# A change to a kernel

A Trainium2 kernel in raw Bass. Each change is traced through the code before it is run; then its result is given, and at the end why.

## The inputs

From the reference program:

~~~python
kernel_name = 'mk_xattn_seq_d1_seqx_r4_342eec'
_drawn_inputs = setup_inputs
def setup_inputs(seed: int=0):
    np.random.seed(seed)
    _w = jnp.asarray
    def _rec_inputs():
        import jax
        import jax.numpy as jnp
        _rk = jax.random.key(seed)
        x = 7.22e-05 + 1 * jax.random.normal(jax.random.fold_in(_rk, 1), (2, 512, 256), jnp.float32)
        _lenS = 512 - jax.random.randint(jax.random.fold_in(_rk, 7), (2,), 0, max(1, 512 // 4) + 1, jnp.int32)
        _lenS2 = 1024 - jax.random.randint(jax.random.fold_in(_rk, 8), (2,), 0, max(1, 1024 // 4) + 1, jnp.int32)
        _ctx_1024P = jax.random.normal(jax.random.fold_in(_rk, 11), (2, 16, 256), jnp.float32)
        _ctx_1024c = jax.random.dirichlet(jax.random.fold_in(_rk, 511), 0.3 * jnp.ones((16,), jnp.float32), (2, 1024))
        _ctx_1024t = jnp.einsum('bsk,bkd->bsd', _ctx_1024c, _ctx_1024P)
        _ctx_1024t = _ctx_1024t * jax.lax.rsqrt(jnp.mean(jnp.square(_ctx_1024t)) + 1e-12) * 0.953939
        ctx_1024 = 4.13588e-05 + 0.999923 * (_ctx_1024t + 0.3 * jax.random.normal(jax.random.fold_in(_rk, 611), (2, 1024, 256), jnp.float32))
        return (x, ctx_1024)
    x, ctx_1024 = _rec_inputs()
    def _L0_xattn_setup():
        import jax, jax.numpy as jnp
        import numpy as np
        N_HEAD, M_DIM, K_DIM, V_DIM = (16, 256, 64, 64)
        LN_EPS = 1e-05
        key = jax.random.key(seed)
        ks = jax.random.split(key, 10)
        B, L = (4, 512)
        q = jax.random.normal(ks[0], (B, L, M_DIM), dtype=jnp.float32)
        k = jax.random.normal(ks[1], (B, L, M_DIM), dtype=jnp.float32)
        v = jax.random.normal(ks[2], (B, L, M_DIM), dtype=jnp.float32)
        s = 1.0 / np.sqrt(M_DIM)
        W_qs = jax.random.normal(ks[3], (M_DIM, N_HEAD * K_DIM), dtype=jnp.float32) * s
        W_ks = jax.random.normal(ks[4], (M_DIM, N_HEAD * K_DIM), dtype=jnp.float32) * s
        W_vs = jax.random.normal(ks[5], (M_DIM, N_HEAD * V_DIM), dtype=jnp.float32) * s
        fc_w = jax.random.normal(ks[6], (N_HEAD * V_DIM, M_DIM), dtype=jnp.float32) * (1.0 / np.sqrt(N_HEAD * V_DIM))
        fc_b = jnp.zeros((M_DIM,), dtype=jnp.float32)
        ln_g = jnp.ones((M_DIM,), dtype=jnp.float32)
        ln_b = jnp.zeros((M_DIM,), dtype=jnp.float32)
        return {'q': q, 'k': k, 'v': v, 'W_qs': W_qs, 'W_ks': W_ks, 'W_vs': W_vs, 'fc_w': fc_w, 'fc_b': fc_b, 'ln_g': ln_g, 'ln_b': ln_b}
    _L0_xattn_all = _L0_xattn_setup()
    _L0_xattn_in = {k: v for k, v in _L0_xattn_all.items() if k in ('W_qs', 'W_ks', 'W_vs', 'fc_w', 'fc_b', 'ln_g', 'ln_b')}
    del _L0_xattn_all
    return {'x': x, 'ctx_1024': ctx_1024, 'L0_xattn_W_qs': _L0_xattn_in['W_qs'], 'L0_xattn_W_ks': _L0_xattn_in['W_ks'], 'L0_xattn_W_vs': _L0_xattn_in['W_vs'], 'L0_xattn_fc_w': _L0_xattn_in['fc_w'], 'L0_xattn_fc_b': _L0_xattn_in['fc_b'], 'L0_xattn_ln_g': _L0_xattn_in['ln_g'], 'L0_xattn_ln_b': _L0_xattn_in['ln_b']}
def setup_inputs(seed=0):
    import zlib
    import numpy as np
    out = dict(_drawn_inputs(seed))
    spreads = {'L0_xattn_fc_b': (0.0, 0.1), 'L0_xattn_ln_g': (1.0, 0.2), 'L0_xattn_ln_b': (0.0, 0.1)}
    factors = {}
    for name, (base, spread) in spreads.items():
        noise = np.random.default_rng([zlib.crc32(name.encode()), seed]).standard_normal(out[name].shape)
        drawn = base * np.exp(spread * noise) if base else spread * noise
        out[name] = jnp.asarray(drawn.astype(out[name].dtype))
    for name, factor in factors.items():
        out[name] = (out[name] * factor).astype(out[name].dtype)
    return out
~~~

## The kernel

This version passes the check below. Parts that the changes do not touch are left out, as marked.

~~~python
import concourse.bass as bass
from concourse import mybir
from contextlib import ExitStack
F32 = mybir.dt.float32
F32R = mybir.dt.float32r
ALU = mybir.AluOpType
ACT = mybir.ActivationFunctionType
AX = mybir.AxisListType
P = 128
B, LQ, LK, D = 2, 512, 1024, 256
HEADS, DH = 16, 64
CC = D // P
PAIRS = HEADS // 2
PHASES = B * PAIRS
QT = LQ // P
KT = LK // P
RUNS = KT // 2
SWEEPS = 2 * QT
FIRST = SWEEPS
BLOCK = 32
GROUPS = PHASES // 2
SCALE = float(DH) ** -0.5
EPS = 1e-5
PRODUCTS = ((0, 0), (0, 1), (1, 0))
TURNS = CC + 2 * CC
LEFT, RIGHT, EXTRA, SINGLE, HEADS = (1, 0), (1, 2), (0, 1), (2,), (3,)
LAST = PHASES - 1
PENULT = LAST - 1
BEGUN = (0, 1, KT * PENULT + 2, KT * PENULT + 3) + tuple(range(KT * LAST, KT * PHASES))
ROWS = {0: 0, PENULT: 1, LAST: 2}
def seeds_before(c):
    return sum(i not in BEGUN for i in range(c + 1))
def prepares(n):
    return n + 2 if n + 2 < PHASES else None
def values_of(n):
    return n // 2 + 1 if n // 2 + 1 < GROUPS else None
def turned_in(n, block):
    if block == 0:
        return {1: 0, 2: 2, 3: 3, 4: 4, 5: 5}.get(n)
    return 1 if n == 1 and block == 1 else None
def extra_sweeps(n):
    return {0: (2, 1, 1), 1: (0, 1, 0)}.get(n, (0, 0, 0))
def sweep_plan():
    plan, at = {}, FIRST
    for n in range(PHASES):
        between = dict(zip((0, 1, 3), extra_sweeps(n)))
        for r in range(RUNS):
            first = 1 if n == 0 and r == 0 else 0
            for name, count in ((("left", r), 1 - first), (("right", r), 1), (("extra", r), between.get(r, 0))):
                plan[(n, *name)] = [i for i in range(at, at + count) if i < SWEEPS * PHASES]
                at += count
    return plan
SWEEP_PLAN = sweep_plan()
# ... lines 54 to 60 left out
        def swept(place, r, banks, n=n):
            return [(("sweep", s), banks) for s in SWEEP_PLAN[n, place, r]]
# ... lines 63 to 92 left out
ORDER = uses_in_order()
PLACE = dict(ORDER)
USE = {key: i for i, key in enumerate(key for key, _ in ORDER if key[0] != "sweep")}
def uses_before():
    holder, before = {}, {}
    for key, banks in ORDER:
        before[key] = sorted({holder[i] for i in banks if i in holder})
        holder.update((i, (key, at)) for at, i in enumerate(banks))
    return before
BEFORE = uses_before()
def build(nc, x, ctx_in, W_qs, W_ks, W_vs, fc_w, fc_b, ln_g, ln_b, out):
    stack = ExitStack()
    with stack:
        def sb(name, shape, dt=F32):
            return stack.enter_context(nc.sbuf_tensor(name, shape, dt))
        def pb(name, width=512):
            return stack.enter_context(nc.psum_tensor(name, [P, width], F32))
        def sem(name):
            return stack.enter_context(nc.semaphore(name))
# ... lines 112 to 119 left out
        wo = [[sb(f"wo{s}_{part}", [P, D], F32R) for part in ("hi", "lo")] for s in range(2)]
        fcb_row, g_row, b_row = (sb(s, [P, D]) for s in ("fcb_row", "g_row", "b_row"))
        q = [[sb(f"q{s}_{part}", [P, LQ], F32R) for part in ("hi", "lo")] for s in range(3)]
        k = [[sb(f"k{s}_{part}", [P, LK], F32R) for part in ("hi", "lo")] for s in range(3)]
# ... lines 124 to 146 left out
        stats = sb("stats", [P, B * QT, 6])
        meanvar = sb("meanvar", [P, B * QT, 2])
        rstd = sb("rstd", [P, B * QT])
        st = [pb(f"st{i}", 1024) for i in range(2)]
        heads = pb("heads")
        aux = pb("aux", 3 * 512)
        def st_bank(i, head):
            return st[i][:, head * 512:(head + 1) * 512]
        def bank(key):
            at = PLACE[key]
            if at == HEADS:
                return heads
            return aux[:, at[0] * 512:(at[0] + 1) * 512]
        def sweep_bank(s, head):
            if s < FIRST:
                return st_bank(s % 2, head)
            at = PLACE["sweep", s][head]
            return aux[:, at * 512:(at + 1) * 512]
        def last_rows(t):
            return st_bank(t // 2, t % 2)
        x_in = [sem(f"x_in{b}") for b in range(B)]
        ctx_loaded = [sem(f"ctx_loaded{i}") for i in range(2 * B)]
        fcb_in, wqk_in, wv_in, wo_in, gb_in, stored = (
            sem(s) for s in ("fcb_in", "wqk_in", "wv_in", "wo_in", "gb_in", "stored"))
        consts_zero, consts = sem("consts_zero"), sem("consts")
        ones_set = sem("ones_set")
        neg_zero, wide_done = sem("neg_zero"), sem("wide_done")
        y_init = sem("y_init")
        wqk_hi, wqk_split = sem("wqk_hi"), sem("wqk_split")
        wv_hi, wv_split = sem("wv_hi"), sem("wv_split")
        wo_hi, wo_split = sem("wo_hi"), sem("wo_split")
        aux_done = sem("aux_done")
        turned_hi, turned_lo = sem("turned_hi"), sem("turned_lo")
        qk_hi, qk_lo = sem("qk_hi"), sem("qk_lo")
        v_kept = sem("v_kept")
        sweep_done, piece_done = sem("sweep_done"), sem("piece_done")
        neg_turned = sem("neg_turned")
        neg_done, negrow_done = sem("neg_done"), sem("negrow_done")
        max_stored, seed_in, seeded = sem("max_stored"), sem("seed_in"), sem("seeded")
        st_done, exp_done = sem("st_done"), sem("exp_done")
        ksum_done, ksum_last = sem("ksum_done"), sem("ksum_last")
        heads_done, heads_kept, den_kept = sem("heads_done"), sem("heads_kept"), sem("den_kept")
        den_blocks, few_done = sem("den_blocks"), sem("few_done")
        recip_done, norm_done, norm_last = sem("recip_done"), sem("norm_done"), sem("norm_last")
        o_hi, o_lo = sem("o_hi"), sem("o_lo")
        y_done = sem("y_done")
        stats_done, var_done = sem("stats_done"), sem("var_done")
        var_eps, rstd_done = sem("var_eps"), sem("rstd_done")
        centred, ln_done = sem("centred"), sem("ln_done")
        scaled_first, gained_first, ln_first = sem("scaled_first"), sem("gained_first"), sem("ln_first")
        ADDS = KT - 1
        def summed(c):
            n, kt = divmod(c, KT)
            return (ksum_last, ADDS * (n - PENULT) + max(kt, 1)) if n >= PENULT else (ksum_done, ADDS * n + max(kt, 1))
        def emptied(key, at=0):
            kind, n = key[0], key[1]
            return {
                "turn": lambda: (turned_lo, TURNS * n + key[2] + 1),
                "q": lambda: (qk_lo, 3 * n + 1),
                "k": lambda: (qk_lo, 3 * n + 2 + key[2]),
                "v": lambda: (v_kept, QT * n + key[2] + 1),
                "den": lambda: (den_kept, n + 1),
                "out": lambda: (y_done, 2 * n + key[2] + 1),
                "max": lambda: (negrow_done, ROWS[n] + 1),
                "sweep": lambda: (piece_done, 2 * n + 1 + at),
            }[kind]()
        maxima = [nc.dram_tensor(f"maxima{i}", (BLOCK * P,), F32, kind="Internal").ap() for i in range(2)]
        block = stack.enter_context(nc.Block())
        @block.sync
        def _(eng):
            def load_wqk(n):
                at = n % PAIRS * P
                for i, src in enumerate((W_qs, W_ks)):
                    eng.dma_start(wqk_raw[:, i, :, :], src.rearrange("(c p) n -> p c n", p=P)
                                  [:, :, at:at + P]).then_inc(wqk_in, 16)
            def load_wv(g):
                at = g % (GROUPS // B) * 2 * P
                eng.dma_start(wv_raw[:, :, :], W_vs.rearrange("(c p) n -> p c n", p=P)
                              [:, :, at:at + 2 * P]).then_inc(wv_in, 16)
            def load_wo(n):
                at = n % PAIRS * P
                eng.dma_start(wo_raw[:, :], fc_w[at:at + P, :]).then_inc(wo_in, 16)
            def load_x(b):
                eng.dma_start(y[:, b * QT:(b + 1) * QT, :],
                              x[b].rearrange("(p t) d -> p t d", t=QT)).then_inc(x_in[b], 16)
            def load_ctx(b, half):
                t = half * KT // 2
                eng.dma_start(ctx_raw[:, b * KT + t:b * KT + t + KT // 2, :],
                              ctx_in[b].rearrange("(p t) d -> p t d", t=KT)[:, t:t + KT // 2, :]) \
                    .then_inc(ctx_loaded[2 * b + half], 16)
            def row(tile, src):
                return eng.dma_start(tile[:, :], src.rearrange("(a n) -> a n", a=1).broadcast_to([P, D]))
            def spread_max(n):
                eng.wait_ge(neg_turned, n + 1)
                eng.dma_start(maxima[n % 2].rearrange("(j b q) -> b j q", j=BLOCK, b=P // BLOCK),
                              negmax_turned[n % 2][:, :]).then_inc(max_stored, 16)
                eng.wait_ge(max_stored, 16 * (n + 1))
                eng.dma_start(seed[n % 2][:, :, :].rearrange("p h q -> p (h q)"),
                              maxima[n % 2][0:2 * LQ].rearrange("(a n) -> a n", a=1).broadcast_to([P, 2 * LQ])) \
                    .then_inc(seed_in, 16)
# ... lines 247 to 251 left out
            load_wqk(1)
            row(fcb_row, fc_b).then_inc(fcb_in, 16)
            load_wo(0)
            eng.wait_ge(wqk_split, 2)
            load_wqk(2)
            load_x(1)
            load_ctx(1, 0)
            load_ctx(1, 1)
            row(g_row, ln_g).then_inc(gb_in, 16)
            row(b_row, ln_b).then_inc(gb_in, 16)
            spread_max(0)
            for n in range(PHASES):
                if n % 2 == 0 and n // 2 + 1 < GROUPS:
                    eng.wait_ge(wv_split, n // 2 + 1)
                    load_wv(n // 2 + 1)
                if n + 3 < PHASES:
                    eng.wait_ge(wqk_split, n + 3)
                    load_wqk(n + 3)
                if n + 1 < LAST:
                    spread_max(n + 1)
                if n:
                    eng.wait_ge(wo_split, n)
                    load_wo(n)
            out_tiles = [out[b].rearrange("(p t) d -> p t d", t=QT) for b in range(B)]
            eng.wait_ge(ln_first, QT)
            eng.dma_start(out_tiles[0], y[:, 0:QT, :]).then_inc(stored, 16)
            for t in range(QT):
                eng.wait_ge(ln_done, t + 1)
                eng.dma_start(out_tiles[1][:, t, :], y[:, QT + t, :]).then_inc(stored, 16)
            eng.wait_ge(stored, 16 * (1 + QT))
        @block.gpsimd
        def _(eng):
            eng.memset(ident[:, :], 0.0).then_inc(consts_zero, 1)
            eng.wait_ge(consts_zero, 1)
            eng.affine_select(out=ident[:, :], in_=ident[:, :], compare_op=ALU.not_equal, fill=1.0, base=0,
                              pattern=[[-1, P]], channel_multiplier=1).then_inc(consts, 1)
            eng.memset(eps[:, :], EPS)
            eng.memset(power[:, :], -0.5)
            def split_wqk(n):
                eng.wait_ge(wqk_in, 32 * (n + 1))
                hi, lo = wqk[n % 2]
                eng.tensor_copy(hi[:, :, :, :], wqk_raw[:, :, :, :]).then_inc(wqk_hi, 1)
                eng.wait_ge(wqk_hi, n + 1)
                eng.tensor_tensor(lo[:, :, :, :], wqk_raw[:, :, :, :], hi[:, :, :, :].bitcast(F32),
                                  ALU.subtract).then_inc(wqk_split, 1)
            def split_wv(g):
                eng.wait_ge(wv_in, 16 * (g + 1))
                eng.tensor_copy(wv[0][:, :, :], wv_raw[:, :, :]).then_inc(wv_hi, 1)
                eng.wait_ge(wv_hi, g + 1)
                eng.tensor_tensor(wv[1][:, :, :], wv_raw[:, :, :], wv[0][:, :, :].bitcast(F32),
                                  ALU.subtract).then_inc(wv_split, 1)
            def split_wo(n):
                eng.wait_ge(wo_in, 16 * (n + 1))
                if n >= 2:
                    eng.wait_ge(aux_done, USE["out", n - 2, 1] + 1)
                hi, lo = wo[n % 2]
                eng.tensor_copy(hi[:, :], wo_raw[:, :]).then_inc(wo_hi, 1)
                eng.wait_ge(wo_hi, n + 1)
                eng.tensor_tensor(lo[:, :], wo_raw[:, :], hi[:, :].bitcast(F32),
                                  ALU.subtract).then_inc(wo_split, 1)
            def start_y(b):
                eng.wait_ge(aux_done, USE["turn", b, CC - 1] + 1)
                tiles = y[:, b * QT:(b + 1) * QT, :]
                bias = fcb_row[:, :].rearrange("p (o d) -> p o d", o=1).broadcast_to([P, QT, D])
                eng.tensor_tensor(tiles, tiles, bias, ALU.add).then_inc(y_init, 1)
            def add_chunk(n, kt):
                c = KT * n + kt
                eng.wait_ge(exp_done, c + 1)
                if kt == 1 and n >= 2:
                    eng.wait_ge(aux_done, USE["den", n - 2] + 1)
                if kt > 1:
                    eng.wait_ge(ksum_done, ADDS * n + kt - 1)
                left = probs[(c - 1) % 4] if kt == 1 else ksum[n % 2]
                eng.tensor_tensor(ksum[n % 2][:, :, :], left[:, :, :], probs[c % 4][:, :, :],
                                  ALU.add).then_inc(ksum_done, 1)
            def normalise(n):
                eng.wait_ge(heads_kept, n + 1)
                eng.wait_ge(recip_done, n + 1)
                eng.tensor_tensor(o_norm[:, :], o_raw[n % 2][:, :], recip[:, :], ALU.mult).then_inc(norm_done, 1)
            def heads_lo(n):
                eng.wait_ge(o_hi, n + 1)
                hi, lo = o_part[n % 2]
                eng.tensor_tensor(lo[:, :], o_norm[:, :], hi[:, :].bitcast(F32),
                                  ALU.subtract).then_inc(o_lo, 1)
            def deviation(t):
                eng.wait_ge(var_done, t + 1)
                eng.tensor_tensor(rstd[:, t:t + 1], meanvar[:, t, 1:2], eps[:, :], ALU.add).then_inc(var_eps, 1)
                eng.wait_ge(var_eps, t + 1)
                eng.tensor_tensor(rstd[:, t:t + 1], rstd[:, t:t + 1], power[:, :], ALU.pow).then_inc(rstd_done, 1)
            def scale_first(t):
                if t == 0:
                    eng.wait_ge(gb_in, 32)
                eng.tensor_scalar(y[:, t, :], y[:, t, :], meanvar[:, t, 0:1], rstd[:, t:t + 1],
                                  ALU.subtract, ALU.mult).then_inc(scaled_first, 1)
                eng.wait_ge(scaled_first, t + 1)
                eng.tensor_tensor(y[:, t, :], y[:, t, :], g_row[:, :], ALU.mult).then_inc(gained_first, 1)
                eng.wait_ge(gained_first, t + 1)
                eng.tensor_tensor(y[:, t, :], y[:, t, :], b_row[:, :], ALU.add).then_inc(ln_first, 1)
            def heads_lo_last(t):
                tokens = slice(t * P, (t + 1) * P)
                eng.wait_ge(o_hi, LAST + t + 1)
                hi, lo = o_part[LAST % 2]
                eng.tensor_tensor(lo[:, tokens], o_norm[:, tokens], hi[:, tokens].bitcast(F32),
                                  ALU.subtract).then_inc(o_lo, 1)
            split_wqk(0)
            eng.wait_ge(consts, 1)
            eng.tensor_tensor(mask[:, :, :],
                              ident[:, 0:QT].rearrange("p (q o) -> p q o", o=1).broadcast_to([P, QT, P]),
                              ident[:, DH:DH + QT].rearrange("p (q o) -> p q o", o=1).broadcast_to([P, QT, P]),
                              ALU.add).then_inc(consts, 1)
            split_wv(0)
            split_wqk(1)
            eng.wait_ge(fcb_in, 16)
            start_y(0)
            eng.wait_ge(aux_done, USE["k", 0, 1] + 1)
            split_wqk(2)
            for n in range(PHASES):
                if n >= 2:
                    normalise(n - 2)
                if n == PENULT:
                    scale_first(0)
                    scale_first(1)
                if n % 2 == 0 and n // 2 + 1 < GROUPS:
                    eng.wait_ge(aux_done, USE["v", n // 2, QT - 1] + 1)
                    split_wv(n // 2 + 1)
                if n < PENULT:
                    add_chunk(n, 1)
                if n + 3 < PHASES:
                    eng.wait_ge(aux_done, USE["k", n + 1, 1] + 1)
                    split_wqk(n + 3)
                if n < PENULT:
                    add_chunk(n, 2)
                    add_chunk(n, 3)
                if n >= 2:
                    heads_lo(n - 2)
                if n:
                    split_wo(n - 1)
                if n == PENULT:
                    scale_first(2)
                    scale_first(3)
                if n == 2:
                    start_y(1)
                if n < PENULT:
                    for kt in range(4, KT):
                        add_chunk(n, kt)
                if n in (PAIRS + 2, PAIRS + 3):
                    deviation(2 * (n - PAIRS - 2))
                    deviation(2 * (n - PAIRS - 2) + 1)
            normalise(LAST - 1)
            heads_lo(LAST - 1)
            split_wo(LAST)
            for t in range(QT):
                heads_lo_last(t)
            for t in range(QT, B * QT):
                deviation(t)
        @block.tensor
        def _(eng):
            def take(key):
                for other, at in BEFORE[key]:
                    eng.wait_ge(*emptied(other, at))
                return bank(key)
            def turn(b, g):
                to = take(("turn", b, g))
                if g < CC:
                    src, tile0, c = y, b * QT, g
                    eng.wait_ge(x_in[b], 16)
                else:
                    half, c = divmod(g - CC, CC)
                    src, tile0 = ctx_raw, b * KT + half * KT // 2
                    eng.wait_ge(ctx_loaded[2 * b + half], 16)
                for i in range(4):
                    last = nc.tensor.transpose(to[:, i * P:(i + 1) * P], src[:, tile0 + i, c * P:(c + 1) * P],
                                               ident[:, :])
                last.then_inc(aux_done, 1)
            def project(key, which, acts, at):
                to = take(key)
                n = key[1]
                for i, (a, b) in enumerate(PRODUCTS):
                    for c in range(CC):
                        last = nc.tensor.matmul(to[:, :], wqk[n % 2][a][:, which, c, :], acts[b][:, c, at:at + 512],
                                                start=(i == 0 and c == 0),
                                                stop=(i == len(PRODUCTS) - 1 and c == CC - 1))
                last.then_inc(aux_done, 1)
            def project_q(n):
                eng.wait_ge(wqk_split, n + 1)
                eng.wait_ge(turned_lo, TURNS * (n // PAIRS) + CC)
                project(("q", n), 0, xT, n // PAIRS * LQ)
            def project_k(n, half):
                eng.wait_ge(turned_lo, TURNS * (n // PAIRS) + CC + CC * (half + 1))
                project(("k", n, half), 1, cT, n // PAIRS * LK + half * 512)
            def project_v(g, j, tiles=(0, 1)):
                key = ("v", g, j)
                to = take(key) if 0 in tiles else bank(key)
                b = g // (GROUPS // B)
                if j == 0:
                    eng.wait_ge(turned_lo, TURNS * (b + 1))
                    eng.wait_ge(wv_split, g + 1)
                for t in tiles:
                    at = b * LK + (2 * j + t) * P
                    for i, (wp, ap) in enumerate(PRODUCTS):
                        for c in range(CC):
                            last = nc.tensor.matmul(to[:, t * 2 * P:(t + 1) * 2 * P], cT[ap][:, c, at:at + P],
                                                    wv[wp][:, c, :], start=(i == 0 and c == 0),
                                                    stop=(i == len(PRODUCTS) - 1 and c == CC - 1))
                if 1 in tiles:
                    last.then_inc(aux_done, 1)
            def sweep(s):
                n, i = divmod(s, SWEEPS)
# ... lines 460 to 464 left out
                if s >= FIRST:
                    take(("sweep", s))
                elif s >= 2:
                    eng.wait_ge(piece_done, 2 * (s - 1))
                qh, kh = q[n % 3][0], k[n % 3][0]
                for head in range(2):
                    rows = slice(head * DH, (head + 1) * DH)
                    last = nc.tensor.matmul(sweep_bank(s, head), qh[rows, qt * P:(qt + 1) * P],
                                            kh[rows, half * 512:(half + 1) * 512], start=True, stop=True)
                last.then_inc(sweep_done, 1)
            def max_rows(n):
                to = take(("max", n))
                eng.wait_ge(wide_done, ROWS[n] + 1)
                nc.tensor.transpose(to[:, 0:P], negmax_wide[:, :], ident[:, :]).then_inc(aux_done, 1)
            def begin_scores(c):
                if c == 0:
                    eng.wait_ge(piece_done, 2 * FIRST)
                    eng.wait_ge(ones_set, 2)
                    eng.wait_ge(negrow_done, 1)
                elif c == KT * PENULT + 2:
                    eng.wait_ge(negrow_done, 2)
                elif c == KT * LAST:
                    eng.wait_ge(negrow_done, 3)
                if c >= 2:
                    eng.wait_ge(exp_done, c - 1)
                for head in range(2):
                    rows = slice(head * DH, (head + 1) * DH)
                    nc.tensor.matmul(st_bank(c % 2, head), ones_r[rows, :],
                                     negrow[rows, :, :].rearrange("p t c -> p (t c)"),
                                     start=True, stop=False, skip_group_check=True)
            def scores(c):
# ... lines 496 to 498 left out
                if c in BEGUN:
                    begin_scores(c)
                else:
                    eng.wait_ge(seeded, seeds_before(c))
                (qh, ql), (kh, kl) = q[n % 3], k[n % 3]
                keys = slice(kt * P, (kt + 1) * P)
                for left, right in ((kh, qh), (kl, qh), (kh, ql)):
                    for head in range(2):
                        rows = slice(head * DH, (head + 1) * DH)
                        last = nc.tensor.matmul(st_bank(c % 2, head), left[rows, keys], right[rows, :],
                                                start=False, stop=left is kh and right is ql, skip_group_check=True)
# ... lines 510 to 525 left out
            def denominators(n):
                to = take(("den", n))
                eng.wait_ge(*summed(KT * n + KT - 1))
                for head in range(2):
                    last = nc.tensor.matmul(to[head * DH:(head + 1) * DH, :], ones[:, :], ksum[n % 2][:, head, :],
                                            start=True, stop=True)
                last.then_inc(aux_done, 1)
            def begin_last_rows(t):
                if t == 0:
                    eng.wait_ge(exp_done, KT * PHASES)
                    eng.wait_ge(o_lo, LAST)
                    eng.wait_ge(wo_split, LAST)
                eng.wait_ge(y_done, 2 * (LAST - 2) + t // 2 + 1)
                for i, (a, b) in enumerate(PRODUCTS):
                    nc.tensor.matmul(last_rows(t)[:, 0:D], o_part[(LAST - 1) % 2][a][:, t * P:(t + 1) * P],
                                     wo[(LAST - 1) % 2][b][:, :], start=(i == 0), stop=False, skip_group_check=True)
                nc.tensor.matmul(last_rows(t)[:, 0:D], ident[:, :], y[:, QT + t, :], start=False, stop=False,
                                 skip_group_check=True)
            def add_last_heads(t):
                if t == 0:
                    eng.wait_ge(wo_split, PHASES)
                eng.wait_ge(o_lo, LAST + t + 1)
                for i, (a, b) in enumerate(PRODUCTS):
                    last = nc.tensor.matmul(last_rows(t)[:, 0:D], o_part[LAST % 2][a][:, t * P:(t + 1) * P],
                                            wo[LAST % 2][b][:, :], start=False, stop=(i == len(PRODUCTS) - 1),
                                            skip_group_check=True)
                last.then_inc(aux_done, 1)
            def project_out(n, half):
                to = take(("out", n, half))
                if half == 0:
                    eng.wait_ge(o_lo, n + 1)
                    eng.wait_ge(wo_split, n + 1)
                for t in range(2):
                    tokens = slice((2 * half + t) * P, (2 * half + t + 1) * P)
                    for i, (a, b) in enumerate(PRODUCTS):
                        last = nc.tensor.matmul(to[:, t * D:(t + 1) * D], o_part[n % 2][a][:, tokens], wo[n % 2][b][:, :],
                                                start=(i == 0), stop=(i == len(PRODUCTS) - 1))
                last.then_inc(aux_done, 1)
            eng.wait_ge(consts, 1)
            for g in range(QT):
# ... lines 566 to 578 left out
            def run(n, r):
                c = KT * n + 2 * r
                for s in SWEEP_PLAN[n, "left", r]:
                    sweep(s)
                scores(c)
                scores(c + 1)
                for s in SWEEP_PLAN[n, "right", r]:
                    sweep(s)
            def half_values(n, r):
                first = KT * n + (r // 2) * 4
                times_v(first)
                times_v(first + 1)
                for s in SWEEP_PLAN[n, "extra", r]:
                    sweep(s)
                times_v(first + 2)
                times_v(first + 3)
            def two_values(n, kt):
                times_v(KT * n + kt)
                times_v(KT * n + kt + 1)
# ... lines 598 to 655 left out
        def _(eng):
            def turn_hi(b, g):
                key = ("turn", b, g)
                eng.wait_ge(aux_done, USE[key] + 1)
                if g < CC:
                    to = xT[0][:, g, b * LQ:(b + 1) * LQ]
                else:
                    half, c = divmod(g - CC, CC)
                    to = cT[0][:, c, b * LK + half * 512:b * LK + (half + 1) * 512]
                nc.scalar.activation(to, bank(key)[:, :], ACT.Copy).then_inc(turned_hi, 1)
            def q_hi(n):
                eng.wait_ge(aux_done, USE["q", n] + 1)
                nc.scalar.activation(q[n % 3][0][:, :], bank(("q", n))[:, :], ACT.Copy, scale=SCALE).then_inc(qk_hi, 1)
            def k_hi(n, half):
                key = ("k", n, half)
                eng.wait_ge(aux_done, USE[key] + 1)
                nc.scalar.activation(k[n % 3][0][:, half * 512:(half + 1) * 512], bank(key)[:, :], ACT.Copy) \
                    .then_inc(qk_hi, 1)
            def keep_v(g, j):
                key = ("v", g, j)
                eng.wait_ge(aux_done, USE[key] + 1)
                nc.scalar.activation(v[g % 2][:, 2 * j:2 * j + 2, :],
                                     bank(key)[:, :].rearrange("p (t n) -> p t n", t=2), ACT.Copy).then_inc(v_kept, 1)
            def keep_heads(n):
                eng.wait_ge(heads_done, n + 1)
                if n >= 2:
                    eng.wait_ge(norm_done, n - 1)
                nc.scalar.activation(o_raw[n % 2][:, :], heads[:, :], ACT.Copy).then_inc(heads_kept, 1)
            def keep_denominators(n):
                eng.wait_ge(aux_done, USE["den", n] + 1)
                if n:
                    eng.wait_ge(den_blocks, n)
                nc.scalar.activation(den[:, :], bank(("den", n))[:, :], ACT.Copy).then_inc(den_kept, 1)
            def heads_hi(n):
                eng.wait_ge(norm_done, n + 1)
                nc.scalar.activation(o_part[n % 2][0][:, :], o_norm[:, :], ACT.Copy).then_inc(o_hi, 1)
            def heads_hi_last(t):
                tokens = slice(t * P, (t + 1) * P)
                eng.wait_ge(norm_last, t + 1)
                nc.scalar.activation(o_part[LAST % 2][0][:, tokens], o_norm[:, tokens], ACT.Copy).then_inc(o_hi, 1)
            def exps(c):
                if c >= 4:
                    eng.wait_ge(*summed(c - 4))
                eng.wait_ge(st_done, c + 1)
                nc.scalar.activation(probs[c % 4][:, :, :], st[c % 2][:, :].rearrange("p (h q) -> p h q", h=2),
                                     ACT.Exp).then_inc(exp_done, 1)
            def seed_scores(c):
                n, kt = divmod(c, KT)
                if n >= PHASES or c in BEGUN:
                    return
                if kt == 0 or c == 2:
                    eng.wait_ge(seed_in, 16 * (n + 1))
                eng.wait_ge(exp_done, c - 1)
                nc.scalar.activation(st[c % 2][:, :].rearrange("p (h q) -> p h q", h=2), seed[n % 2][:, :, :],
                                     ACT.Copy).then_inc(seeded, 1)
            eng.dma_start(y[:, 0:QT, :], x[0].rearrange("(p t) d -> p t d", t=QT)).then_inc(x_in[0], 16)
            eng.dma_start(ctx_raw[:, 0:QT, :], ctx_in[0].rearrange("(p t) d -> p t d", t=KT)[:, 0:QT, :]) \
# ... lines 713 to 744 left out
                seed_scores(c + 4)
                seed_scores(c + 5)
                if n >= 2:
                    heads_hi(n - 2)
                if n:
                    keep_denominators(n - 1)
                exps(c + 4)
                exps(c + 5)
                if values_of(n):
                    keep_v(values_of(n), 2 * (n % 2))
                if turned_in(n, 1) is not None:
                    turn_hi(1, turned_in(n, 1))
                seed_scores(c + 6)
                seed_scores(c + 7)
                if values_of(n):
                    keep_v(values_of(n), 2 * (n % 2) + 1)
                exps(c + 6)
                exps(c + 7)
                seed_scores(c + 8)
                seed_scores(c + 9)
                if n == LAST:
                    heads_hi(n - 1)
            for t in range(QT):
                heads_hi_last(t)
        @block.vector
        def _(eng):
            nc.vector.memset(ones[:, :], 1.0).then_inc(ones_set, 1)
            nc.vector.memset(negmax_wide[:, :], 0.0).then_inc(neg_zero, 1)
            nc.vector.memset(negmax[:, :].bitcast(F32), 0.0).then_inc(neg_zero, 1)
            nc.vector.memset(ones_r[:, :].bitcast(F32), 1.0).then_inc(ones_set, 1)
            def turn_lo(b, g):
                key = ("turn", b, g)
                if g < CC:
                    hi, lo = (part[:, g, b * LQ:(b + 1) * LQ] for part in xT)
                else:
                    half, c = divmod(g - CC, CC)
                    hi, lo = (part[:, c, b * LK + half * 512:b * LK + (half + 1) * 512] for part in cT)
                eng.wait_ge(turned_hi, TURNS * b + g + 1)
                nc.vector.tensor_tensor(lo, bank(key)[:, :], hi.bitcast(F32), ALU.subtract).then_inc(turned_lo, 1)
            def q_lo(n):
                eng.wait_ge(qk_hi, 3 * n + 1)
                hi, lo = q[n % 3]
                nc.vector.scalar_tensor_tensor(lo[:, :], bank(("q", n))[:, :], SCALE, hi[:, :].bitcast(F32),
                                               ALU.mult, ALU.subtract).then_inc(qk_lo, 1)
            def k_lo(n, half):
                eng.wait_ge(qk_hi, 3 * n + 2 + half)
                hi, lo = (part[:, half * 512:(half + 1) * 512] for part in k[n % 3])
                nc.vector.tensor_tensor(lo, bank(("k", n, half))[:, :], hi.bitcast(F32), ALU.subtract) \
                    .then_inc(qk_lo, 1)
            def pieces(s):
# ... lines 795 to 803 left out
                if s < FIRST:
                    both = st[s % 2][:, :]
                else:
                    at = PLACE["sweep", s][0]
                    both = aux[:, at * 512:(at + 2) * 512]
                nc.vector.tensor_reduce(piece[n % 2][:, half, :, qt], both.rearrange("p (h k) -> p h k", h=2),
                                        AX.X, ALU.max, negate=True).then_inc(piece_done, 2)
            def piece_of_head(s, head):
                n, i = divmod(s, SWEEPS)
                half, qt = divmod(i, QT)
                eng.wait_ge(sweep_done, s + 1)
                nc.vector.tensor_reduce(piece[n % 2][:, half, head:head + 1, qt], sweep_bank(s, head),
                                        AX.X, ALU.max, negate=True).then_inc(piece_done, 1)
            def join_max(n):
                eng.wait_ge(piece_done, 2 * SWEEPS * (n + 1))
                if n == 0:
                    eng.wait_ge(neg_zero, 2)
                else:
                    eng.wait_ge(neg_turned, n)
                nc.vector.tensor_reduce(negmax[:, 0:2 * QT].rearrange("p (h c) -> p h c", h=2),
                                        piece[n % 2][:, :, :, :].rearrange("p f h t -> p h t f"),
                                        AX.X, ALU.min).then_inc(neg_done, 1)
            def turn_max(n):
                eng.wait_ge(neg_done, n + 1)
                if n >= 2:
                    eng.wait_ge(max_stored, 16 * (n - 1))
                nc.vector.transpose(negmax_turned[n % 2][:, :], negmax[:, :].bitcast(F32)).then_inc(neg_turned, 1)
            def widen_max(n):
                eng.wait_ge(neg_done, n + 1)
                if n == PENULT:
                    eng.wait_ge(aux_done, USE["max", 0] + 1)
                elif n:
                    eng.wait_ge(aux_done, USE["max", n - 1] + 1)
                nc.vector.tensor_copy(negmax_wide[:, :].rearrange("p (h c) -> p h c", h=2)[:, :, 0:QT],
                                      negmax[:, 0:2 * QT].bitcast(F32).rearrange("p (h c) -> p h c", h=2)) \
                    .then_inc(wide_done, 1)
            def mask_max(n):
                eng.wait_ge(aux_done, USE["max", n] + 1)
                if n == LAST:
                    eng.wait_ge(st_done, KT * PENULT + 4)
                elif n:
                    eng.wait_ge(st_done, 2)
                else:
                    eng.wait_ge(consts, 2)
                rows = bank(("max", n))[:, 0:P].rearrange("p (o c) -> p o c", o=1).broadcast_to([P, QT, P])
                nc.vector.tensor_tensor(negrow[:, :, :], rows, mask[:, :, :], ALU.mult).then_inc(negrow_done, 1)
            def reciprocals(n):
                if n == LAST:
                    eng.wait_ge(aux_done, USE["den", n] + 1)
                    src = bank(("den", n))
                else:
                    eng.wait_ge(den_kept, n + 1)
                    src = den
# ... lines 857 to 866 left out
            def normalise_last(t):
                tokens = slice(t * P, (t + 1) * P)
                if t == 0:
                    eng.wait_ge(heads_done, PHASES)
                    eng.wait_ge(recip_done, PHASES)
                    eng.wait_ge(o_lo, LAST)
                nc.vector.tensor_tensor(o_norm[:, tokens], heads[:, tokens], recip[:, tokens],
                                        ALU.mult).then_inc(norm_last, 1)
            def add_chunk(n, kt):
                c = KT * n + kt
                eng.wait_ge(exp_done, c + 1)
                if kt == 1:
                    eng.wait_ge(aux_done, USE["den", n - 2] + 1)
                if kt > 1:
                    eng.wait_ge(ksum_last, ADDS * (n - PENULT) + kt - 1)
                left = probs[(c - 1) % 4] if kt == 1 else ksum[n % 2]
                nc.vector.tensor_tensor(ksum[n % 2][:, :, :], left[:, :, :], probs[c % 4][:, :, :],
                                        ALU.add).then_inc(ksum_last, 1)
            def add_y(n, half):
                key = ("out", n, half)
                b = n // PAIRS
                eng.wait_ge(aux_done, USE[key] + 1)
                if n % PAIRS == 0:
                    eng.wait_ge(y_init, b + 1)
                else:
                    eng.wait_ge(y_done, 2 * (n - 1) + half + 1)
                tiles = y[:, b * QT + 2 * half:b * QT + 2 * half + 2, :]
                nc.vector.tensor_tensor(tiles, bank(key)[:, :].rearrange("p (t d) -> p t d", d=D), tiles,
                                        ALU.add).then_inc(y_done, 1)
            def row_statistics(t):
                if t >= QT:
                    eng.wait_ge(aux_done, USE["row", t - QT] + 1)
                rows = y[:, t, :] if t < QT else last_rows(t - QT)[:, 0:D]
                nc.vector.bn_stats(stats[:, t, :], rows).then_inc(stats_done, 1)
            def row_moments(t):
                eng.wait_ge(stats_done, t + 1)
                nc.vector.bn_aggr(meanvar[:, t, :], stats[:, t, :]).then_inc(var_done, 1)
            def centre(t):
                if t == QT:
                    eng.wait_ge(gb_in, 32)
                eng.wait_ge(var_done, t + 1)
                nc.vector.scalar_tensor_tensor(y[:, t, :], last_rows(t - QT)[:, 0:D], meanvar[:, t, 0:1], g_row[:, :],
                                               ALU.subtract, ALU.mult).then_inc(centred, 1)
            def scale_rows(t):
                eng.wait_ge(rstd_done, t + 1)
                eng.wait_ge(centred, t - QT + 1)
                nc.vector.scalar_tensor_tensor(y[:, t, :], y[:, t, :], rstd[:, t:t + 1], b_row[:, :],
                                               ALU.mult, ALU.add).then_inc(ln_done, 1)
            for g in range(TURNS):
                turn_lo(0, g)
            q_lo(0)
            k_lo(0, 0)
            pieces(0)
            pieces(1)
            k_lo(0, 1)
            for s in range(2, FIRST):
                pieces(s)
            join_max(0)
            turn_max(0)
            widen_max(0)
            mask_max(0)
            q_lo(1)
            k_lo(1, 0)
            for n in range(PHASES):
                s = {at[1:]: sweeps for at, sweeps in SWEEP_PLAN.items() if at[0] == n}
                def swept(*places):
                    for place, r in places:
                        for i in s[place, r]:
                            pieces(i)
                def adds(first, count):
                    if n >= PENULT:
                        for kt in range(first, first + count):
                            add_chunk(n, kt)
                swept(("left", 0), ("right", 0))
# ... lines 941 to 944 left out
                if n == 0:
# ... lines 946 to 949 left out
                    pieces(s["extra", 0][1])
                elif prepares(n):
                    q_lo(n + 2)
                    if turned_in(n, 0) is not None:
# ... lines 954 to 981 left out
                    join_max(1)
                    turn_max(1)
                if n:
                    reciprocals(n - 1)
                adds(4, 2)
                if turned_in(n, 1) is not None:
                    turn_lo(1, turned_in(n, 1))
                if n >= 2 and n < LAST:
                    add_y(n - 2, 0)
                    add_y(n - 2, 1)
                if n == PENULT:
                    mask_max(LAST)
                swept(("left", 3), ("right", 3))
                adds(6, 2)
                if n == LAST:
                    add_y(n - 2, 0)
                    add_y(n - 2, 1)
                swept(("extra", 3))
            reciprocals(LAST)
            for t in range(QT):
                normalise_last(t)
            for t in range(QT):
                row_statistics(QT + t)
                row_moments(QT + t)
                centre(QT + t)
                if t:
                    scale_rows(QT + t - 1)
            scale_rows(B * QT - 1)
_INS = ['x', 'ctx_1024', 'L0_xattn_W_qs', 'L0_xattn_W_ks', 'L0_xattn_W_vs', 'L0_xattn_fc_w', 'L0_xattn_fc_b',
        'L0_xattn_ln_g', 'L0_xattn_ln_b']
def kernel(**inputs):
    import numpy as _np
    import concourse.bacc as _bacc
    from concourse import mybir as _mybir
    from concourse.bass_utils import run_bass_kernel_spmd as _run
    nc = _bacc.Bacc("TRN2", target_bir_lowering=False, num_devices=1)
    arrays, args = {}, []
    for name in _INS:
        a = _np.ascontiguousarray(inputs[name])
        arrays[f"in_{name}"] = a
        args.append(nc.dram_tensor(f"in_{name}", a.shape, _mybir.dt.from_np(a.dtype), kind="ExternalInput").ap())
    args.append(nc.dram_tensor("out_0", (B, LQ, D), _mybir.dt.float32, kind="ExternalOutput").ap())
    build(nc, *args)
    r = _run(nc, [arrays], core_ids=[0])
    return r.results[0]["out_0"]
~~~

## The check

Each version is built for the chip and then run in the instruction-level simulator with its race detector on. The run must end, and the outputs must be finite and agree with the reference within bounds. A version can fail by a data race, a semaphore race, a deadlock, NaN or inf, wrong values, a read of memory that it has not written, or a refusal by the build. The simulator fills memory that was never written with NaN and refuses most reads of bytes that still belong to an earlier tile.

## Change 1, to the kernel above

~~~diff
--- before.py
+++ after.py
@@ -193,6 +193,7 @@
         stats_done, var_done = sem("stats_done"), sem("var_done")
         var_eps, rstd_done = sem("var_eps"), sem("rstd_done")
         centred, ln_done = sem("centred"), sem("ln_done")
+        rows_kept, ln_second = sem("rows_kept"), sem("ln_second")
         scaled_first, gained_first, ln_first = sem("scaled_first"), sem("gained_first"), sem("ln_first")
         ADDS = KT - 1
         def summed(c):
@@ -275,8 +276,8 @@
             out_tiles = [out[b].rearrange("(p t) d -> p t d", t=QT) for b in range(B)]
             eng.wait_ge(ln_first, QT)
             eng.dma_start(out_tiles[0], y[:, 0:QT, :]).then_inc(stored, 16)
-            for t in range(QT):
-                eng.wait_ge(ln_done, t + 1)
+            for t, (finished, count) in enumerate(((ln_done, 1), (ln_second, 1), (ln_done, 2), (ln_done, 3))):
+                eng.wait_ge(finished, count)
                 eng.dma_start(out_tiles[1][:, t, :], y[:, QT + t, :]).then_inc(stored, 16)
             eng.wait_ge(stored, 16 * (1 + QT))
         @block.gpsimd
@@ -347,6 +348,14 @@
                 eng.tensor_tensor(y[:, t, :], y[:, t, :], g_row[:, :], ALU.mult).then_inc(gained_first, 1)
                 eng.wait_ge(gained_first, t + 1)
                 eng.tensor_tensor(y[:, t, :], y[:, t, :], b_row[:, :], ALU.add).then_inc(ln_first, 1)
+            def finish_rows(t):
+                eng.wait_ge(rows_kept, 1)
+                eng.tensor_scalar(y[:, t, :], y[:, t, :], meanvar[:, t, 0:1], rstd[:, t:t + 1],
+                                  ALU.subtract, ALU.mult).then_inc(scaled_first, 1)
+                eng.wait_ge(scaled_first, QT + 1)
+                eng.tensor_tensor(y[:, t, :], y[:, t, :], g_row[:, :], ALU.mult).then_inc(gained_first, 1)
+                eng.wait_ge(gained_first, QT + 1)
+                eng.tensor_tensor(y[:, t, :], y[:, t, :], b_row[:, :], ALU.add).then_inc(ln_second, 1)
             def heads_lo_last(t):
                 tokens = slice(t * P, (t + 1) * P)
                 eng.wait_ge(o_hi, LAST + t + 1)
@@ -402,8 +411,11 @@
             split_wo(LAST)
             for t in range(QT):
                 heads_lo_last(t)
-            for t in range(QT, B * QT):
-                deviation(t)
+            deviation(QT)
+            deviation(QT + 1)
+            finish_rows(QT + 1)
+            deviation(QT + 2)
+            deviation(QT + 3)
         @block.tensor
         def _(eng):
             def take(key):
@@ -766,6 +778,8 @@
                     heads_hi(n - 1)
             for t in range(QT):
                 heads_hi_last(t)
+            eng.wait_ge(aux_done, USE["row", 1] + 1)
+            nc.scalar.activation(y[:, QT + 1, :], last_rows(1)[:, 0:D], ACT.Copy).then_inc(rows_kept, 1)
         @block.vector
         def _(eng):
             nc.vector.memset(ones[:, :], 1.0).then_inc(ones_set, 1)
@@ -894,9 +908,11 @@
                 nc.vector.tensor_tensor(tiles, bank(key)[:, :].rearrange("p (t d) -> p t d", d=D), tiles,
                                         ALU.add).then_inc(y_done, 1)
             def row_statistics(t):
-                if t >= QT:
+                if t == QT + 1:
+                    eng.wait_ge(rows_kept, 1)
+                elif t >= QT:
                     eng.wait_ge(aux_done, USE["row", t - QT] + 1)
-                rows = y[:, t, :] if t < QT else last_rows(t - QT)[:, 0:D]
+                rows = y[:, t, :] if t < QT or t == QT + 1 else last_rows(t - QT)[:, 0:D]
                 nc.vector.bn_stats(stats[:, t, :], rows).then_inc(stats_done, 1)
             def row_moments(t):
                 eng.wait_ge(stats_done, t + 1)
@@ -909,7 +925,7 @@
                                                ALU.subtract, ALU.mult).then_inc(centred, 1)
             def scale_rows(t):
                 eng.wait_ge(rstd_done, t + 1)
-                eng.wait_ge(centred, t - QT + 1)
+                eng.wait_ge(centred, max(t - QT, 1))
                 nc.vector.scalar_tensor_tensor(y[:, t, :], y[:, t, :], rstd[:, t:t + 1], b_row[:, :],
                                                ALU.mult, ALU.add).then_inc(ln_done, 1)
             for g in range(TURNS):
@@ -1003,10 +1019,12 @@
             for t in range(QT):
                 row_statistics(QT + t)
                 row_moments(QT + t)
-                centre(QT + t)
-                if t:
-                    scale_rows(QT + t - 1)
-            scale_rows(B * QT - 1)
+                if t != 1:
+                    centre(QT + t)
+                if t == 2:
+                    scale_rows(QT)
+            scale_rows(QT + 2)
+            scale_rows(QT + 3)
 _INS = ['x', 'ctx_1024', 'L0_xattn_W_qs', 'L0_xattn_W_ks', 'L0_xattn_W_vs', 'L0_xattn_fc_w', 'L0_xattn_fc_b',
         'L0_xattn_ln_g', 'L0_xattn_ln_b']
 def kernel(**inputs):
~~~

### Trace

1. The diff, in order.
- Semaphores `rows_kept` and `ln_second` are added.
- The sync loop for the four stores of batch 1 waits on (ln_done,1), (ln_second,1), (ln_done,2), (ln_done,3), and reads `y[:, 4..7, :]`.
- GpSimd gains `finish_rows(t)`: three ops in place on `y[:, t, :]`, using `meanvar`, `rstd`, `g_row`, `b_row`, `scaled_first`, `gained_first`, `ln_second`.
- The GpSimd tail becomes deviation(4), deviation(5), finish_rows(5), deviation(6), deviation(7).
- ScalarE gains a final Copy of `last_rows(1)[:, 0:D]` into `y[:, 5, :]`, which increments `rows_kept`.
- `row_statistics(5)` waits on `rows_kept` and reads `y`.
- `scale_rows` waits on `centred` >= max(t - 4, 1).
- The VectorE tail skips centre(5) and scale_rows(5).

2. Store counts. ScaleE-side work is not involved here; the VectorE tail emits scale_rows(4), scale_rows(6), scale_rows(7), so `ln_done` goes 1, 2, 3. The stores of rows 4, 6 and 7 wait for 1, 2 and 3. Row 5 waits for `ln_second` 1, incremented by the last op of finish_rows. Five stores in all still bring `stored` to 80 = 16 * (1 + QT). The counts agree.

3. `centred`. The increments come from centre(4), centre(6), centre(7): 1, 2, 3. scale_rows(4) waits for max(0, 1) = 1, scale_rows(6) for 2, scale_rows(7) for 3. Each wait covers exactly the centre of its own row, since one engine increments in its FIFO order.

4. `scaled_first` and `gained_first`. scale_first(0..3) brings both to 4 at n = 14. finish_rows(5) adds one to each and waits for QT + 1 = 5. `ln_first` stays at 4, as the sync queue expects. The in-place chain on `y[:, 5, :]` is therefore waited between its three ops.

5. Could the ScalarE copy read an unfinished row, or overwrite `y` too early? It waits on `aux_done` >= `USE["row", 1] + 1`, the increment of add_last_heads(1). The identity matmul that reads `y[:, 5, :]` is in begin_last_rows, part of the same accumulation and earlier on TensorE. The Trainium skill (TensorE page) says matmuls complete in program order. begin_last_rows also waits for the second-last `y_done` of that half, so add_y is over. The overwrite is ordered by that wait.

6. PSUM banks. last_rows(0) is st[0] columns 0:512, last_rows(1) is st[0] columns 512:1024, and rows 2 and 3 are the two halves of st[1]. Each is its own 2 KiB bank. ScalarE reads row 1 while VectorE reads row 0 and TensorE may write rows 2 and 3. VectorE no longer reads row 1's bank. No bank is shared at one time.

7. Could the new ScalarE wait close a cycle? It follows heads_hi_last(0..3), which need `norm_last` up to 4. VectorE issues all four normalise_last before row_statistics, and these do not need `rows_kept`. GpSimd's heads_lo_last(0..3) come before deviation(4). TensorE needs `o_lo` up to LAST + 2 for row 1, supplied there. So `rows_kept` arrives, VectorE goes on to var_done 6, and deviation(5) can run. scale_rows(4) sits after statistics of row 6 and needs rstd_done 5, which deviation(4) gives without VectorE's help beyond var_done 5. scale_rows(6) needs rstd_done 7, from deviation(6), behind finish_rows(5). finish_rows needs only `rows_kept` and its own counters. No cycle.

8. Write after read on `y[:, 5, :]`: bn_stats(5) reads it on VectorE and finish_rows overwrites it on GpSimd. deviation(5) has `eng.wait_ge(var_done, t + 1)` with 6; row_moments(5) increments to 6 after waiting for `stats_done` 6. The read is finished before GpSimd writes. The same wait orders the read of `meanvar[:, 5, 0:1]`. The copy written by ScalarE is covered by `rows_kept` 1.

9. Other operands of finish_rows. `g_row` and `b_row` are covered by GpSimd's earlier `eng.wait_ge(gb_in, 32)` in scale_first(0). All operands are in SBUF, so GpSimd touches no PSUM. The form of tensor_scalar is the one scale_first uses.

10. Who writes `rstd[:, 5:6]` before finish_rows reads it? deviation(5) issues the add with `var_eps`, waits `var_eps` >= 6, then issues `ALU.pow).then_inc(rstd_done, 1)`, which brings `rstd_done` to 6. The next GpSimd lines are `eng.wait_ge(rows_kept, 1)` and the tensor_scalar with `rstd[:, t:t + 1]`. Does any wait between them include completion of the pow? `rows_kept` comes from ScalarE after `aux_done` of row 1, which depends on heads_lo_last, far earlier than the pow. In fact `rows_kept` is already satisfied, because var_done 6 itself follows it. No wait on `rstd_done` exists on GpSimd. The read of the power's result directly follows its write with no semaphore.

11. Is program order on GpSimd enough? The Trainium skill's GPSIMD page says completion of one Pool instruction does not hold back the next; a core starts its next share as soon as its own share is finished. Its stale-read case is about partitions of another core, while here each partition reads its own, so that page alone does not prove stale bytes. It also gives no completion order that a later access could rest on. The printed code treats same-partition dependencies as needing a wait: `var_eps` between add and pow on this very column, `scaled_first`, `gained_first`, `ksum_done`, `wqk_hi`.

12. Does the earlier use in scale_first have the same gap? deviation(0..3) run at n = 10 and n = 11. Before scale_first(0) at n = 14, GpSimd waits through later own increments, for instance `ksum_done` in add_chunk of n = 12 and 13. Those completions come after the pow in the strict FIFO. That use is ordered; the new one has no such op in between. VectorE's scale_rows does wait on `rstd_done`, but never for row 5 now.

13. Left out in part: begin_scores, pieces, project_v, reciprocals, scores, sweep, times_v, uses_in_order. None carries the `rstd` dependence, whose writer and reader are printed in full.

14. Weighing. Counts, banks, ScalarE copy and progress close. What remains is the read of `rstd[:, 5:6]` right behind its pow on GpSimd, unordered by any wait and present on every schedule. The race detector is expected to report it before values are compared. The remaining doubt is whether the detector accepts same-partition order within GpSimd. The forecast is a data race on `rstd`.

Verdict before the run: it fails with a data race (chance of passing: 10 in 100).

### Result

The version failed with a data race.

~~~text
RaceCondition: Single-core race (core 0)
READ(rstd) without proper synchronization with prior op WRITE(rstd) which is Pool instruction #248, but this READ is only synchronized with Pool instructions through #247.
Prior Instruction I-854 :  PL TensorTensor wait:S[var_eps]>=6 out=[dt.float32@rstd_set+5:[[8, 128], [1, 1]]] in=[dt.float32@rstd_set+5:[[8, 128], [1, 1]], dt.float32@power_set:[[1, 128], [1, 1]]] op=AluOpType.pow  update:S[rstd_done]++1
Current Instruction I-856 :  PL TensorScalarPtr wait:S[rows_kept]>=1 out=[dt.float32@y_set+1280:[[2048, 128], [1, 256]]] in=[dt.float32@y_set+1280:[[2048, 128], [1, 256]], dt.float32@meanvar_set+10:[[16, 128], [1, 1]], dt.float32@rstd_set+5:[[8, 128], [1, 1]]] op0=AluOpType.subtract reverse0=False op1=AluOpType.mult reverse1=False apply_transpose=False is_tensor_scalar_addr=False is_scalar_tensor_tensor=False is_tensor_tensor_scan=False negate_second_output=False  update:S[scaled_first]++1
~~~

## Trying a fix

Step 10 found this fault. I-854 is the pow of deviation(5), which writes `rstd` column 5 as Pool #248; I-856, the first op of finish_rows(5), reads it while synchronized only through #247. A wait for `rstd_done` 6 is missing.

~~~diff
--- before.py
+++ after.py
@@ -351,4 +351,5 @@
             def finish_rows(t):
                 eng.wait_ge(rows_kept, 1)
+                eng.wait_ge(rstd_done, t + 1)
                 eng.tensor_scalar(y[:, t, :], y[:, t, :], meanvar[:, t, 0:1], rstd[:, t:t + 1],
                                   ALU.subtract, ALU.mult).then_inc(scaled_first, 1)
~~~

With t = 5 the wait asks for `rstd_done` 6: four increments from deviation(0..3), then one each from deviation(4) and deviation(5), all issued before it on GpSimd. It therefore covers the pow and cannot close a cycle. No count changes. The later ops of finish_rows already wait for one another, and `var_done` 6 orders the reads of `y` and `meanvar`. A second, hidden fault is the remaining risk. Chance of passing: 91 in 100.

The patched version passed the check.

The pass confirms that the missing order behind `deviation(5)` was the fault, and shows no second one in the simulator; the patched version was not run on a chip. The wait cures it and keeps the whole change. It gives up only the start of finish_rows(5)'s first op before the pow completes. The printed code shows no other place to mend: `scale_first` stays ordered, as step 12 found. That `var_done` 6 belongs to row 5 rests on the calls of `row_moments(0)` to `row_moments(3)`, which are among the left-out VectorE lines.

## Why change 1 failed

The rule comes from the message: issue order on Pool does not count as completion, so in this check a GpSimd op that reads an earlier GpSimd op's result needs a wait that covers the write, or an explicit drain between them. In the passing kernel, row 5 was scaled by VectorE's `scale_rows`, behind its own wait on `rstd_done`; `scale_first` was covered by the later `ksum_done` waits.

Chip harm is unclear (not run). Both operands start at partition 0 and span 128, so each core reads what it wrote itself.

The trace in hindsight. The forecast of a data race on `rstd` was right, and step 10 decided it. Step 12 correctly separated `scale_first`.

Step 5 is false in "the second-last `y_done` of that half". For row 1 the wait is 2 * 13 + 0 + 1 = 27, which is `add_y(13, 0)`, the last add for that half; its conclusion that `add_y` is over stands. Step 5 also rests on the order in `uses_in_order`, partly left out, for the `aux_done` count.

Step 13 is false in listing `begin_scores` and `project_v` as left out in part: both are printed in full, while no line of the definition of `times_v` is printed. Nothing in the forecast rests on that.

The result settles step 14's doubt: the detector does object to same-partition order within Pool. The patched version's pass supports the closed counts and progress in the simulator. On the chip, step 11's doubt stays open.

To carry over. When work moves to GpSimd from an engine that waited on a GpSimd semaphore, check that a wait (or an explicit drain) before the new reader covers the last GpSimd write of each operand it reads; such a wait is one for that write's own increment, or for one ordered after it, as the `ksum_done` waits of step 12 are. A wait on another engine's semaphore helps only if that increment is itself ordered after the write.
